# A change to a kernel

A Trainium2 kernel in raw Bass. Each change is traced through the code before it is run; then its result is given, and at the end why.

## The inputs

The reference program's inputs, by name, type and shape:

~~~text
x: float32 [50000, 96]
src: int32 [50000]
dst: int32 [50000]
edge_attr_32: float32 [50000, 32]
L0_gnn_W: float32 [96, 96]
L0_gnn_b: float32 [96]
L1_gnn_W1_msg: float32 [96, 96]
L1_gnn_W1_edge: float32 [32, 96]
L1_gnn_W1_root: float32 [96, 96]
L1_gnn_b1: float32 [96]
L1_gnn_W2_msg: float32 [96, 96]
L1_gnn_W2_edge: float32 [32, 96]
L1_gnn_W2_root: float32 [96, 96]
L1_gnn_b2: float32 [96]
L2_gnn_W: float32 [96, 96]
L2_gnn_b: float32 [96]
L3_gnn_W: float32 [96, 96]
L3_gnn_att_src: float32 [96]
L3_gnn_att_dst: float32 [96]
L3_gnn_bias: float32 [96]
~~~

## The kernel

This version passes the check below. Parts that the changes do not touch are left out, as marked.

~~~python
import numpy as np
import concourse.bass as bass
from concourse import mybir
from contextlib import ExitStack
F32 = mybir.dt.float32
I32 = mybir.dt.int32
F16 = mybir.dt.float16
ALU = mybir.AluOpType
ACT = mybir.ActivationFunctionType
D = 96
DE = 32
Q = 8
# ... lines 13 to 17 left out
NCH = K // Q
# ... lines 19 to 21 left out
COUNT, ROW = D, D + 1
# ... lines 23 to 29 left out
assert N_NODES == N_EDGES and NCH * Q == K and K < 1 << BITS
# ... lines 31 to 39 left out
def tiles(c):
    return Q if c < NCH else 1
def cols(c):
    return slice(c * Q, c * Q + tiles(c))
def rows(table, c):
    if c < NCH:
        return table[0:EP, :].rearrange("(p k) d -> p k d", p=128)[:, c * Q:(c + 1) * Q, :]
    return table[EP:TR, :].rearrange("(p k) d -> p k d", k=1)
STARTS = [b * Q for b in range(NCH - 1)] + [K - 8, K - 4, K - 2, K, K + 1]
NL = len(STARTS) - 2
def width(c):
    return STARTS[c + 1] - STARTS[c]
def span(c):
    return slice(STARTS[c], STARTS[c + 1])
def part_of(table, c):
    if c < NL:
        return table[0:EP, :].rearrange("(p k) d -> p k d", p=128)[:, span(c), :]
    return table[EP:TR, :].rearrange("(p k) d -> p k d", k=1)
def place(G, c):
    slot, first = STARTS[c] // Q % G.shape[1], STARTS[c] % Q
    return G[:, slot, first:first + width(c), :]
def fours(c):
    return sum((width(i) + 3) // 4 for i in range(c))
class Landed:
    def __init__(self, k, name, slots):
        self.slots = [k.sem(f"{name}_gathered{s}") for s in range(slots)]
        self.late = [k.sem(f"{name}_late{c}") for c in range(NCH, NL)]
    def of(self, c):
# ... lines 68 to 73 stand in the diff
    return sum(STARTS[c] // Q % slots == s for c in range(NL))
def rounds(n, s, of):
    return (n - s + of - 1) // of
def clear(sp, sems):
    numbers = sorted(s.num for s in sems)
    firsts = [n for n in numbers if n - 1 not in numbers]
    lasts = [n for n in numbers if n + 1 not in numbers]
    for first, last in zip(firsts, lasts):
        sp.sem_clear(range(first, last + 1))
def turn(pe, psum, tile_of, n, ident):
    for q in range(n):
        last = pe.transpose(psum[0:D, q * 128:(q + 1) * 128], tile_of(q), ident[:, :])
# ... lines 86 to 98 left out
def norm_stats(dve, tile_of, n, st, mv, u, done):
# ... lines 100 to 103 left out
        last = dve.bn_aggr(mv[:, u, q, :], st[:, q, :])
    last.then_inc(done, 1)
def norm_shift(dve, mv, rstd, shift, u, n, done):
    dve.scalar_tensor_tensor(shift[:, u, 0:n], mv[:, u, 0:n, 0], -1.0, rstd[:, u, 0:n],
                             ALU.mult, ALU.mult).then_inc(done, 1)
def norm_apply(act, tile_of, out_of, rstd, shift, u, n):
    for q in range(n):
        last = act.activation(out_of(q), tile_of(q), ACT.Identity, bias=shift[:, u, q:q + 1],
                              scale=rstd[:, u, q:q + 1])
    return last
def segment_kernel(nc, x, src_k, dst_ext, dst_before, starts, edge_k, W0, b0, W1m, W1e, W1r, b1, W2m, W2e, W2r, b2,
                   Wg, bg, Wa, att, ba, out):
    ctx = ExitStack()
    with ctx:
        def sb(name, shape, dt=F32):
            return ctx.enter_context(nc.sbuf_tensor(name, shape, dt))
        def sem(name):
            return ctx.enter_context(nc.semaphore(name))
# ... lines 122 to 131 left out
        first, second, third, fourth, fifth = (ctx.enter_context(Stage(nc)) for _ in range(5))
        k.ident = sb("ident", [128, 128])
        k.before = sb("before", [128, 128])
# ... lines 135 to 147 left out
        k.restart = sb("restart", [128, K])
        k.carry_from = sb("carry_from", [128, 128])
        k.carry_into = sb("carry_into", [128, 128])
        k.through = sb("through", [D, 128])
# ... lines 152 to 156 left out
        numbering(nc, k, first, src_k, dst_ext)
        k.O = sb("O", [128, K + 1, D])
        entry(nc, k, first, x, dst_before, starts, xs, b0)
        layer0(nc, k, second, first, xs, h0, t1, r1, W0, W1m, W1r, b1)
        first.close()
        layer1(nc, k, third, second, "a", t1, r1, h1, edge_k, W1e, (t2, r2), (W2m, W2r, b2))
        second.close()
        layer1(nc, k, fourth, third, "b", t2, r2, h1b, edge_k, W2e, (t3,), None)
        k.own = sb("own", [128, K + 1, 2])
        third.close()
        layer2(nc, k, fifth, fourth, t3, h2, t4, Wg, bg, Wa, att, ba)
        fourth.close()
        layer3(nc, k, fifth, t4, h3, out)
def numbering(nc, k, stage, src_k, dst_ext):
    EXACT = 3
    ctx = ExitStack()
    with ctx:
        def sb(name, shape, dt=F32):
            return ctx.enter_context(nc.sbuf_tensor("nu_" + name, shape, dt))
        def ps(name):
            return ctx.enter_context(nc.psum_tensor("nu_" + name, [128, 512], F32))
# ... lines 178 to 181 left out
        last = sb("last", [128, K])
# ... lines 183 to 213 left out
        W = sb("W", [128, 2, 912])
        part = sb("part", [128, 656])
        E = sb("E", [128, 2, K])
# ... lines 217 to 233 left out
        flat = lambda at: dst_ext[at:at + EP].rearrange("(p j) -> p j", p=128)
# ... lines 235 to 241 left out
        def _(pool):
# ... lines 243 to 252 left out
            pool.memset(k.before[:, :], 1.0).then_inc(zeroed, 1)
            pool.memset(k.ident[:, :], 0.0).then_inc(zeroed, 1)
            pool.memset(ones[:, :], 1.0).then_inc(consts, 1)
            pool.wait_ge(zeroed, 2)
            pool.affine_select(out=k.before[:, :], in_=k.before[:, :], compare_op=ALU.is_gt, fill=0.0,
                               base=0, pattern=[[1, 128]], channel_multiplier=-1).then_inc(consts, 1)
            pool.affine_select(out=k.ident[:, :], in_=k.ident[:, :], compare_op=ALU.not_equal, fill=1.0,
                               base=0, pattern=[[-1, 128]], channel_multiplier=1).then_inc(consts, 1)
        @block.vector
        def _(dve):
# ... lines 263 to 290 left out
            def window_bits():
# ... lines 292 to 295 left out
                dve.tensor_scalar(q0_diag[:, :], k.ident[:, :], q0[:, 0:1], None, ALU.mult).then_inc(diagonal, 1)
# ... lines 297 to 307 left out
            def compress(b):
                step, a, z = 1 << b, amount[:, b % 2, :], amount[:, (b + 1) % 2, :]
# ... lines 310 to 315 left out
                dve.tensor_tensor(z[:, 0:K - step], z[:, 0:K - step], moving[:, step:K], ALU.bitwise_or)
                dve.drain()
            for c in range(NCH):
# ... lines 319 to 333 left out
            dve.wait_ge(tallied, NCH)
# ... lines 335 to 351 left out
            for i, b in enumerate(reversed(range(BITS))):
                step, n, a, z = 1 << b, K + (1 << b) - 1, W[:, i % 2, :], W[:, (i + 1) % 2, :]
                dve.tensor_scalar(part[:, 0:n], a[:, step:step + n], bit[:, 0, b:b + 1], None, ALU.mult)
                dve.drain()
                dve.scalar_tensor_tensor(z[:, 0:n], a[:, 0:n], bit[:, 1, b:b + 1], part[:, 0:n],
                                         ALU.mult, ALU.add)
                dve.drain()
            dve.tensor_copy(E[:, 0, :], W[:, BITS % 2, 0:K])
            dve.drain()
            for i, b in enumerate(reversed(range(BITS))):
                step, a, z = 1 << b, E[:, i % 2, :], E[:, (i + 1) % 2, :]
                dve.tensor_copy(z, a)
                dve.drain()
                dve.copy_predicated(z[:, step:K], moved[:, b, step:K], a[:, 0:K - step])
                dve.drain()
            dve.copy_predicated(E[:, BITS % 2, :], lasti[:, :], k.dstf[:, :])
            dve.drain()
            dve.tensor_copy(k.nidx[:, 0:K], E[:, BITS % 2, :])
            dve.tensor_copy(k.nidx[:, FIX:FIX + 1], k.dstf[:, 0:1])
        @block.scalar
        def _(act):
            act.wait_ge(consts, 8)
            act.wait_ge(keyed, 1)
            for c in range(NCH):
# ... lines 376 to 384 left out
        def _(pe):
            pe.wait_ge(consts, 8)
            pe.wait_ge(totals, 1)
            pe.matmul(psO[:, 0:1], k.before[:, :], upto[:, K - 1:K], start=True, stop=True).then_inc(offsets, 1)
            pe.wait_ge(diagonal, 1)
            pe.matmul(psQ[:, 0:128], ones[:, :], q0_diag[:, :], start=True, stop=True).then_inc(spread_q, 1)
            for c in range(NCH):
                pe.wait_ge(hot_ready, c + 1)
                for q in range(EXACT):
                    pe.matmul(psC[:, 0:K], hot_hi[:, c % 2, q, :], hot_lo[:, c % 2, q, :],
                              start=c + q == 0, stop=c == NCH - 1 and q == EXACT - 1)
                pe.wait_ge(upto_ready, c + 1)
                for q in range(EXACT, Q):
                    done = pe.matmul(psU[:, 0:K], hot_hi[:, c % 2, q, :], hot_lo[:, c % 2, q, :],
                                     start=c == 0 and q == EXACT, stop=c == NCH - 1 and q == Q - 1)
                done.then_inc(tallied, 1)
            pe.wait_ge(row_sums, 1)
            pe.matmul(psO[:, 1:2], k.before[:, :], summed[:, K - 1:K], start=True, stop=True).then_inc(row_offs, 1)
# ... lines 403 to 405 left out
def entry(nc, k, stage, x, dst_before, starts, xs, b0):
    RING = 8
    HOT = 4
    NHOT = K // HOT
    YRING = 4
    HELD_BACK = NCH - 7
    ctx = ExitStack()
    with ctx:
        def sb(name, shape, dt=F32):
            return ctx.enter_context(nc.sbuf_tensor("en_" + name, shape, dt))
        def ps(name, banks=1):
            return ctx.enter_context(nc.psum_tensor("en_" + name, [128, banks * 512], F32))
# ... lines 418 to 429 left out
        after = sb("after", [128, 128])
# ... lines 431 to 436 left out
        halves = lambda at, n: spare[:, at // 2:(at + n) // 2].bitcast(F16)
        width = 2 * HOT * K
# ... lines 439 to 466 left out
        def _(sp):
# ... lines 468 to 471 left out
            def load(c):
                u = c % YRING
                if c >= YRING:
                    sp.wait_ge(x_out[u], 16 * (c // YRING))
                sp.dma_start(y[:, u, :, 0:D], rows(x, c)).then_inc(x_in[u], 16)
            for c in range(YRING - 1):
                load(c)
            for c in range(NCH):
# ... lines 480 to 482 left out
                if c + YRING - 1 < NCH:
                    load(c + YRING - 1)
            for u in range(YRING):
                sp.wait_ge(x_out[u], 16 * rounds(NCH, u, YRING))
        @block.gpsimd
        def _(pool):
# ... lines 489 to 492 left out
            for c in range(NCH + 1):
# ... lines 494 to 498 left out
                for q in range(tiles(c)):
                    at = c * Q + q
                    pool.indirect_dma_start(k.O[:, at, :], None, x,
                                            bass.IndirectOffsetOnAxis(k.nidx[:, at:at + 1], 0))\
                        .then_inc(placed[c % RING], 16)
        @block.vector
        def _(dve):
# ... lines 506 to 524 left out
            dve.tensor_scalar(k.restart[:, :], k.cont[:, :], -1.0, BIG, ALU.add, ALU.mult)
# ... lines 526 to 544 left out
            for c in range(NHOT + 1):
                u, n = c % 2, HOT if c < NHOT else 1
                at = slice(c * HOT, c * HOT + n)
                alike = lambda keys: (k.iota_hi[:, :].unsqueeze(1).to_broadcast([128, n, 128]),
                                      keys[:, at].unsqueeze(2).to_broadcast([128, n, 128]), ALU.is_equal)
# ... lines 550 to 561 left out
                at = slice(c * HOT, c * HOT + n) if c < NHOT else slice(0, 1)
                dve.tensor_tensor(hot_hi_k[:, u, 0:n, :], hot_hi[:, u, 0:n, :],
                                  column[:, at].unsqueeze(2).to_broadcast([128, n, 128]), ALU.mult)\
# ... lines 565 to 580 left out
            for c in range(NCH + 1):
                if c < NCH:
# ... lines 583 to 591 left out
            dve.scalar_tensor_tensor(k.carry_from[:, :], ends[:, 0, :], k.dstf[:, K - 1:K], k.before[:, :],
# ... lines 593 to 607 left out
        def _(act):
# ... lines 609 to 626 left out
            for c in range(NCH):
# ... lines 628 to 632 left out
        def _(pe):
            for c in range(NHOT + 1):
                u, n = c % 2, HOT if c < NHOT else 1
                first, final = c == 0, c == NHOT
                if c < NHOT:
                    pe.wait_ge(s_hot, c + 1)
                    pe.wait_ge(s_signs, c + 1)
                    for q in range(HOT):
                        done = pe.matmul(psS[:, 0:K], hot_s_hi[:, u, q, :], hot_s_lo[:, u, q, :],
                                         start=c + q == 0, stop=c * HOT + q == K - 1)
                    done.then_inc(s_tallied, 1)
                pe.wait_ge(weighted_p, c + 1)
                pe.wait_ge(weighted_k, c + 1)
                for q in range(n):
                    pe.matmul(psA[:, 0:K], hot_hi_p[:, u, q, :], hot_lo[:, u, q, :], start=first and q == 0, stop=final)
                for q in range(n):
                    done = pe.matmul(psB[:, 0:K], hot_hi_k[:, u, q, :], hot_lo[:, u, q, :],
                                     start=first and q == 0, stop=final)
                done.then_inc(tallied, 1)
def layer0(nc, k, stage, old, xs, hist, t1, r1, W0, Wm, Wr, b):
    SLOTS = 4
    HALF = Q // 2
    ctx = ExitStack()
    with ctx:
        def sb(name, shape, dt=F32):
            return ctx.enter_context(nc.sbuf_tensor("l0_" + name, shape, dt))
        def ps(name, banks):
            return ctx.enter_context(nc.psum_tensor("l0_" + name, [128, banks * 512], F32))
# ... lines 661 to 664 left out
        G = sb("G", [128, SLOTS, Q, YW])
# ... lines 666 to 680 left out
        kept = [sem(f"kept{s}") for s in range(SLOTS)]
        headed = k.sem("l0_headed")
        ready = sem("ready")
        chained = sem("chained")
# ... lines 685 to 701 left out
        LAST = NL + 2
        block = ctx.enter_context(nc.Block())
        @block.sync
        def _(sp):
            clear(sp, old.sems)
            sp.dma_start(w0[:, :], W0).then_inc(weights, 16)
            sp.dma_start(w[0:D, 0:D], Wm).then_inc(weights, 16)
# ... lines 709 to 715 stand in the diff
                if c >= 0:
                    u, n = c % 2, width(c)
                    sp.wait_ge(taken, c + 1)
                    sp.dma_start(part_of(t1, c), tr_out[:, u, 0:n, 0:D]).then_inc(stored[u], 16)
                    sp.dma_start(part_of(r1, c), tr_out[:, u, 0:n, D:2 * D]).then_inc(stored[u], 16)
            for u in range(2):
                sp.wait_ge(stored[u], 32 * rounds(NL + 1, u, 2))
        @block.gpsimd
        def _(pool):
            for c in range(NL):
                s = c % SLOTS
                if SLOTS <= c < NCH:
                    pool.wait_ge(turned_s, fours(c - SLOTS + 1))
                    pool.wait_ge(counted, c - SLOTS + 1)
                    pool.wait_ge(chained, c - SLOTS + 2)
                    pool.wait_ge(kept[s], 16 * (c // SLOTS))
                for q in range(width(c)):
                    at = STARTS[c] + q
                    pool.indirect_dma_start(tile(c)[:, q, :], None, xs,
                                            bass.IndirectOffsetOnAxis(k.src[:, at:at + 1], 0))\
                        .then_inc(gathered.of(c), 16)
            for s in range(SLOTS):
                pool.wait_ge(kept[s], 16 * kept_in(s, SLOTS))
            pool.indirect_dma_start(F[:, 0, :], None, hist, bass.IndirectOffsetOnAxis(k.hrow[:, 0:1], 0))\
                .then_inc(headed, 16)
        @block.vector
        def _(dve):
            dve.memset(w[D:D + 1, 0:D], 0.0)
            dve.memset(xT[D:D + 1, :, :], 1.0).then_inc(ready, 1)
            def chain(c):
                dve.wait_ge(gathered.of(c), gathered.by(c))
                S = tile(c)
                dve.tensor_copy(k.src[:, span(c)], S[:, :, ROW])
                dve.drain()
                for q in range(width(c)):
                    at = STARTS[c] + q
                    if at:
                        before = S[:, q - 1, 0:ROW] if q else tile(c - 1)[:, width(c - 1) - 1, 0:ROW]
                        done = dve.scalar_tensor_tensor(S[:, q, 0:ROW], before, k.cont[:, at:at + 1],
                                                        S[:, q, 0:ROW], ALU.mult, ALU.add)
                        if q < width(c) - 1:
                            dve.drain()
                done.then_inc(chained, 1)
            def close():
                dve.wait_ge(carried, 1)
                dve.wait_ge(headed, 16)
                dve.tensor_tensor(F[:, 0, 0:ROW], F[:, 0, 0:ROW], sums, ALU.add).then_inc(chained, 1)
            def join(c):
# ... lines 764 to 771 left out
                for q in range(n):
                    at = STARTS[c] + q
                    last = dve.scalar_tensor_tensor(k.O[:, at, :], N[:, q, 0:D], inv[:, c % 4, q:q + 1],
                                                    k.O[:, at, :], ALU.mult, ALU.add)
                last.then_inc(joined, 1)
                dve.drain()
                norm_stats(dve, lambda q: k.O[:, STARTS[c] + q, :], n, st, mv, u, measured)
            def factors(c):
                u, n = c % 2, width(c)
                dve.wait_ge(rooted, c + 1)
                dve.reciprocal(rstd[:, u, 0:n], rstd[:, u, 0:n])
# ... lines 783 to 790 stand in the diff
                if t == NL:
                    close()
        @block.scalar
        def _(act):
            def count(c):
                act.wait_ge(chained, c + 1)
# ... lines 797 to 803 left out
            def apply(c):
                act.wait_ge(factored, c + 1)
                own = lambda q: k.O[:, STARTS[c] + q, :]
                norm_apply(act, own, own, rstd, shift, c % 2, width(c)).then_inc(normed, 1)
            def copy(c, i, psum, to, turned, multiplied, copied):
                part = parts(c)[i]
                lanes = slice(part[0] * 128, (part[-1] + 1) * 128)
                act.wait_ge(turned, fours(c) + i + 1)
                if c >= 2:
                    act.wait_ge(multiplied, c - 1)
                act.activation(to[0:D, c % 2, lanes], psum[0:D, 0:len(part) * 128], ACT.Copy).then_inc(copied, 1)
# ... lines 815 to 847 left out
        def _(pe):
            pe.wait_ge(ready, 1)
            pe.wait_ge(weights, 64)
            def turn_half(c, i, psum, tile_of, copied, turned):
                part = parts(c)[i]
                if c + i:
                    pe.wait_ge(copied, fours(c) + i)
                turn(pe, psum, lambda q: tile_of(part[q]), len(part), k.ident).then_inc(turned, 1)
            def turn_s(c, i):
                pe.wait_ge(chained, c + 1)
                turn_half(c, i, psS, lambda q: tile(c)[:, q, 0:D], copied_s, turned_s)
            def turn_x(c, i):
                pe.wait_ge(normed, c + 1)
                turn_half(c, i, psX, lambda q: k.O[:, STARTS[c] + q, :], copied_x, turned_x)
            def mix(c):
                pe.wait_ge(copied_s, fours(c + 1))
# ... lines 864 to 868 left out
            def multiply(c):
                pe.wait_ge(copied_x, fours(c + 1))
# ... lines 871 to 892 left out
def layer1(nc, k, stage, old, name, table, root_rows, hist, edge_k, We, to, node):
    first = name == "a"
    SLOTS = 4
    HELD = 3
    ctx = ExitStack()
    with ctx:
        def sb(tag, shape, dt=F32):
            return ctx.enter_context(nc.sbuf_tensor(f"l1{name}_{tag}", shape, dt))
        def ps(tag, banks):
            return ctx.enter_context(nc.psum_tensor(f"l1{name}_{tag}", [128, banks * 512], F32))
        def sem(tag):
            return stage.sem(f"l1{name}_{tag}")
        we = sb("we", [DE, D])
        G = sb("G", [128, SLOTS, Q, D])
        F = sb("F", [128, 1, D])
        R = sb("R", [128, HELD, Q, D])
        edge = sb("edge", [DE, 2, Q // 2 * 128])
        chain_in = sb("chain_in", [D, 128])
        chain_out = sb("chain_out", [D, 129])
        if first:
# ... lines 913 to 926 left out
        WAYS = 1 if first else 2
        psE = [ps(f"psE{u}", 2) for u in range(WAYS)]
        E = [half[:, :].rearrange("p (q d) -> p q d", q=Q) for half in psE]
# ... lines 930 to 932 left out
        kept = [sem(f"kept{s}") for s in range(SLOTS)]
        edge_in = [sem(f"edge_in{u}") for u in range(2)]
        rows_in = [sem(f"rows_in{s}") for s in range(HELD)]
        headed = k.sem(f"l1{name}_headed")
        edged = sem("edged")
        if first:
            added = sem("added")
        chained = sem("chained")
# ... lines 941 to 943 left out
        joined = sem("joined")
        stored = [sem(f"stored{u}") for u in range(2)]
        if first:
            turned, copied, multiplied = sem("turned"), sem("copied"), sem("multiplied")
            taken_t, taken_r = sem("taken_t"), sem("taken_r")
        else:
# ... lines 950 to 956 stand in the diff
        def _(sp):
            clear(sp, old.sems)
            sp.dma_start(we[:, :], We).then_inc(weights, 16)
            if first:
                Wm, Wr, b = node
                sp.dma_start(w[0:D, 0:D], Wm).then_inc(weights, 16)
# ... lines 963 to 974 stand in the diff
            def store(c):
                u, n = c % 2, width(c)
                if first:
                    sp.wait_ge(taken_t, c + 1)
                    sp.dma_start(part_of(to[0], c), t_out[:, u, 0:n, :]).then_inc(stored[u], 16)
                    sp.wait_ge(taken_r, c + 1)
                    sp.dma_start(part_of(to[1], c), r_out[:, u, 0:n, :]).then_inc(stored[u], 16)
# ... lines 982 to 994 stand in the diff
                sp.wait_ge(stored[u], (32 if first else 16) * rounds(NL + 1, u, 2))
        @block.gpsimd
        def _(pool):
            for c in range(NL):
                s = c % SLOTS
                if SLOTS <= c < NCH:
                    pool.wait_ge(joined, c - SLOTS + 1)
                    pool.wait_ge(chained, c - SLOTS + 2)
                    pool.wait_ge(kept[s], 16 * (c // SLOTS))
                for q in range(width(c)):
                    at = STARTS[c] + q
                    pool.indirect_dma_start(tile(c)[:, q, :], None, table,
                                            bass.IndirectOffsetOnAxis(k.src[:, at:at + 1], 0))\
                        .then_inc(gathered.of(c), 16)
            for s in range(SLOTS):
                pool.wait_ge(kept[s], 16 * kept_in(s, SLOTS))
            pool.indirect_dma_start(F[:, 0, :], None, hist, bass.IndirectOffsetOnAxis(k.hrow[:, 0:1], 0))\
                .then_inc(headed, 16)
        @block.vector
        def _(dve):
            if first:
                dve.memset(w[D:D + 1, 0:D], 0.0)
                dve.memset(xT[D:D + 1, :], 1.0)
# ... lines 1018 to 1039 stand in the diff
                done.then_inc(chained, 1)
            def close():
                dve.wait_ge(ends_turned, 1)
                dve.tensor_copy(chain_in[:, :], psE[0][0:D, 0:128])
                dve.drain()
                dve.tensor_tensor_scan(chain_out[:, 1:129], k.through[:, :], chain_in[:, :], 0.0, ALU.add, ALU.max)\
                   .then_inc(ends_chained, 1)
                dve.wait_ge(carried, 1)
                dve.wait_ge(headed, 16)
                dve.scalar_tensor_tensor(F[:, 0, :], psE[0][:, 512:512 + D], k.no_carry[:, 0:1], F[:, 0, :],
                                         ALU.add, ALU.max)
                dve.drain()
            def join(c):
# ... lines 1053 to 1056 left out
                if c < NL:
                    for q in range(n):
                        at = STARTS[c] + q
                        last = dve.scalar_tensor_tensor(R[:, s, q, :], tile(c)[:, q, :], k.lastok[:, at:at + 1],
# ... lines 1061 to 1064 left out
                if first:
                    dve.scalar_tensor_tensor(r, r, LEAK, r, ALU.mult, ALU.max).then_inc(joined, 1)
                else:
# ... lines 1068 to 1071 left out
                    norm_stats(dve, lambda q: k.O[:, STARTS[c] + q, :], n, st, mv, c % 2, measured)
            def factors(c):
                dve.wait_ge(rooted, c + 1)
                norm_shift(dve, mv, rstd, shift, c % 2, width(c), factored)
            def weigh(c):
                u, n = c % 2, width(c)
                dve.wait_ge(exped, c + 1)
# ... lines 1079 to 1086 stand in the diff
                    weigh(t - 1)
                if t == NL:
# ... lines 1089 to 1094 stand in the diff
        def _(act):
            if not first:
                act.preload_act_table_set("natural_log_exp_and_others")
            act.wait_ge(ready, 1)
            def copy(c):
                act.wait_ge(turned, c + 1)
                if c >= 1:
# ... lines 1102 to 1116 left out
            def apply(c):
                u, n = c % 2, width(c)
                act.wait_ge(factored, c + 1)
                own = lambda q: k.O[:, STARTS[c] + q, :]
# ... lines 1121 to 1129 left out
            for t in range(LAST + 1):
                if first:
                    if t >= 1:
                        take(t - 1)
                    if t < NL + 1:
                        copy(t)
                elif t >= 1:
                    root(t - 1)
                    apply(t - 1)
        @block.tensor
        def _(pe):
# ... lines 1141 to 1162 stand in the diff
                pe.wait_ge(chained, NL)
                pe.transpose(psE[0][0:D, 0:128], tile(NL - 1)[:, width(NL - 1) - 1, :], k.ident[:, :]).then_inc(ends_turned, 1)
                pe.wait_ge(ends_chained, 1)
                pe.transpose(psE[0][:, 512:512 + D], chain_out[:, 0:128], k.ident[0:D, 0:D]).then_inc(carried, 1)
            def turn_rows(c):
                pe.wait_ge(joined, c + 1)
                if c >= 1:
                    pe.wait_ge(copied, c)
                turn(pe, psT, lambda q: R[:, c % HELD, q, :], width(c), k.ident).then_inc(turned, 1)
            def multiply(c):
                pe.wait_ge(copied, c + 1)
                if c >= 1:
                    pe.wait_ge(taken_r, c)
                for q in range(width(c)):
                    last = pe.matmul(P[:, q, 0:2 * D], xT[:, q * 128:(q + 1) * 128], w[:, :], start=True, stop=True)
                last.then_inc(multiplied, 1)
            edges(0)
# ... lines 1180 to 1187 stand in the diff
                    turn_rows(t)
def layer2(nc, k, stage, old, table, hist, t4, Wg, bg, Wa, att, ba):
    SLOTS = 3
    W2 = 2 * D
    ctx = ExitStack()
    with ctx:
        def sb(name, shape, dt=F32):
            return ctx.enter_context(nc.sbuf_tensor("l2_" + name, shape, dt))
        def ps(name, banks):
            return ctx.enter_context(nc.psum_tensor("l2_" + name, [128, banks * 512], F32))
# ... lines 1198 to 1203 left out
        G = sb("G", [128, SLOTS, Q, W2])
# ... lines 1205 to 1229 left out
        kept = [sem(f"kept{s}") for s in range(SLOTS)]
        headed = k.sem("l2_headed")
        chained = sem("chained")
# ... lines 1233 to 1239 left out
        added = sem("added")
        measured = sem("measured")
        rooted = sem("rooted")
        factored = sem("factored")
        normed = sem("normed")
        turned_x = sem("turned_x")
        copied_x = sem("copied_x")
        multiplied = sem("multiplied")
        taken = sem("taken")
# ... lines 1249 to 1255 stand in the diff
        def _(sp):
            clear(sp, old.sems)
            sp.dma_start(wg[0:D, :], Wg).then_inc(weights, 16)
            sp.dma_start(wg[D:D + 1, :], bg).then_inc(weights, 16)
            sp.dma_start(w4[0:D, 0:D], Wa).then_inc(weights, 16)
            sp.dma_start(att_in[:, :], att).then_inc(weights, 16)
# ... lines 1262 to 1270 stand in the diff
                    sp.dma_start(part_of(t4, c), t_out[:, u, 0:n, :]).then_inc(stored[u], 16)
            for u in range(2):
                sp.wait_ge(stored[u], 16 * rounds(NL + 1, u, 2))
        @block.gpsimd
        def _(pool):
            for c in range(NL):
                s = c % SLOTS
                if SLOTS <= c < NCH:
                    pool.wait_ge(joined, c - SLOTS + 1)
                    pool.wait_ge(kept[s], 16 * (c // SLOTS))
                for q in range(width(c)):
                    at = STARTS[c] + q
                    pool.indirect_dma_start(tile(c)[:, q, :], None, table,
                                            bass.IndirectOffsetOnAxis(k.src[:, at:at + 1], 0))\
                        .then_inc(gathered.of(c), 16)
            for s in range(SLOTS):
                pool.wait_ge(kept[s], 16 * kept_in(s, SLOTS))
            pool.indirect_dma_start(F[:, 0, :], None, hist, bass.IndirectOffsetOnAxis(k.hrow[:, 0:1], 0))\
                .then_inc(headed, 16)
        @block.vector
        def _(dve):
# ... lines 1292 to 1298 left out
            def chain(c):
                S = tile(c)
                dve.wait_ge(gathered.of(c), gathered.by(c))
                dve.drain()
                for q in range(width(c)):
                    at = STARTS[c] + q
                    if at:
                        before = S[:, q - 1, :] if q else tile(c - 1)[:, width(c - 1) - 1, :]
                        done = dve.scalar_tensor_tensor(S[:, q, :], before, k.cont[:, at:at + 1], S[:, q, :],
                                                        ALU.mult, ALU.add)
                        if q < width(c) - 1:
                            dve.drain()
                done.then_inc(chained, 1)
            def close():
                dve.wait_ge(carried, 1)
                dve.tensor_copy(carry[:, :], sums).then_inc(copied, 1)
                dve.wait_ge(headed, 16)
                dve.drain()
                dve.tensor_tensor(F[:, 0, :], F[:, 0, :], carry[:, :], ALU.add).then_inc(chained, 1)
            def join(c):
# ... lines 1319 to 1323 left out
                if c < NL:
                    for q in range(n):
                        at = STARTS[c] + q
                        last = dve.scalar_tensor_tensor(inv[:, u, q, :], inv[:, u, q, :], k.lastok[:, at:at + 1],
                                                        k.O[:, at, :], ALU.mult, ALU.add)
# ... lines 1329 to 1331 left out
            def measure(c):
                u, n = c % 2, width(c)
                dve.wait_ge(mixed, c + 1)
                dve.tensor_tensor(k.O[:, span(c), :], k.O[:, span(c), :], N[:, 0:n, 0:D], ALU.add).then_inc(added, 1)
                dve.drain()
                norm_stats(dve, lambda q: k.O[:, STARTS[c] + q, :], n, st, mv, u, measured)
            def factors(c):
                dve.wait_ge(rooted, c + 1)
                norm_shift(dve, mv, rstd, shift, c % 2, width(c), factored)
            def take_own(c):
                dve.wait_ge(taken, c + 1)
                dve.tensor_copy(k.own[:, span(c), :], t_out[:, c % 2, 0:width(c), D:D + 2]).then_inc(taken_own, 1)
            for t in range(LAST + 1):
                for c in due(t - 4, LATE):
# ... lines 1346 to 1355 stand in the diff
        def _(act):
            def invert(c):
                u, n = c % 2, width(c)
                v = inv[:, u, 0:n, :]
                act.wait_ge(chained, c + 1)
                if c >= 2:
# ... lines 1362 to 1376 left out
            def apply(c):
                act.wait_ge(factored, c + 1)
                own = lambda q: k.O[:, STARTS[c] + q, :]
# ... lines 1380 to 1396 left out
            for t in range(LAST + 1):
                for c in due(t - 2, LATE):
                    copy_v(c)
                for c in due(t - 6, LATE):
                    take(c)
                for c in due(t - 5, LATE):
                    copy_x(c)
                for c in due(t - 4, LATE):
                    apply(c)
                for c in due(t - 3, LATE):
                    root(c)
                for c in due(t, LATE):
                    invert(c)
        @block.tensor
        def _(pe):
            pe.wait_ge(weights, 80)
            pe.wait_ge(ready, 2)
            pe.transpose(psT[0:D, 0:D], w4[0:D, 0:D], k.ident[0:D, 0:D]).then_inc(set_up, 1)
# ... lines 1415 to 1417 left out
            def turn_v(c):
# ... lines 1419 to 1421 left out
                turn(pe, psT, lambda q: inv[:, c % 2, q, :], width(c), k.ident).then_inc(turned_v, 1)
            def mix(c):
                pe.wait_ge(copied_v, c + 1)
                if c >= 1:
                    pe.wait_ge(added, c)
# ... lines 1427 to 1429 left out
            def turn_x(c):
# ... lines 1431 to 1433 left out
                turn(pe, psX, lambda q: k.O[:, STARTS[c] + q, :], width(c), k.ident).then_inc(turned_x, 1)
# ... lines 1435 to 1443 left out
            for t in range(LAST + 1):
                for c in due(t - 2, LATE):
                    mix(c)
                for c in due(t - 5, LATE):
                    multiply(c)
                for c in due(t - 4, LATE):
# ... lines 1450 to 1456 stand in the diff
    SLOTS = 4
    W3 = D + 1
    SCORE, TOP = D, D + 1
    ctx = ExitStack()
    with ctx:
        def sb(name, shape, dt=F32):
            return ctx.enter_context(nc.sbuf_tensor("l3_" + name, shape, dt))
        def ps(name):
            return ctx.enter_context(nc.psum_tensor("l3_" + name, [128, 512], F32))
        def sem(name):
            return stage.sem("l3_" + name)
        G = sb("G", [128, SLOTS, Q, YW])
# ... lines 1469 to 1495 left out
        kept = [sem(f"kept{s}") for s in range(SLOTS)]
# ... lines 1497 to 1503 left out
        chained = sem("chained")
# ... lines 1505 to 1524 left out
        def _(sp):
            for t in range(NL + 2):
                if t < NL + 1:
                    if t >= 2:
                        sp.wait_ge(mixed, t - 1)
                    sp.dma_start(H[:, t % 2, 0:width(t), :], part_of(t4, t)).then_inc(rows_in[t % 2], 16)
                c = t - 1
                if 0 <= c < NL:
                    sp.wait_ge(chained, c + 1)
                    sp.dma_start(part_of(hist, c), tile(c)).then_inc(kept[STARTS[c] // Q % SLOTS], 16)
        @block.gpsimd
        def _(pool):
            def gather(c):
                s = c % SLOTS
                if SLOTS <= c < NCH:
                    pool.wait_ge(joined, c - SLOTS + 1)
                    pool.wait_ge(chained, c - SLOTS + 2)
                    pool.wait_ge(kept[s], 16 * (c // SLOTS))
                for q in range(width(c)):
                    at = STARTS[c] + q
                    pool.indirect_dma_start(tile(c)[:, q, :], None, t4,
                                            bass.IndirectOffsetOnAxis(k.src[:, at:at + 1], 0))\
                        .then_inc(gathered.of(c), 16)
            def head():
                for s in range(SLOTS):
                    pool.wait_ge(kept[s], 16 * kept_in(s, SLOTS))
                pool.indirect_dma_start(F[:, 0, :], None, hist, bass.IndirectOffsetOnAxis(k.hrow[:, 0:1], 0))\
                    .then_inc(headed, 16)
            def scatter(c):
                u = c % 2
                pool.wait_ge(normed, c + 1)
                for q in range(width(c)):
                    at = STARTS[c] + q
                    pool.indirect_dma_start(out, bass.IndirectOffsetOnAxis(k.nidx[:, at:at + 1], 0),
                                            k.O[:, at, :], None, bounds_check=NP - 1,
                                            oob_is_err=False).then_inc(scattered[u], 16)
            for t in range(NL + 3):
                for c in range(NCH - 1, NL) if t == NCH - 1 else range(t, min(t + 1, NCH - 1)):
# ... lines 1563 to 1570 left out
        def _(dve):
# ... lines 1572 to 1587 left out
            def score(c):
                u, at, n = c % 2, STARTS[c], width(c)
                S = tile(c)
                before, now = top[:, at:at + n], top[:, at + 1:at + n + 1]
                if c >= 2:
                    dve.wait_ge(exped, c - 1)
                dve.wait_ge(gathered.of(c), gathered.by(c))
                dve.tensor_tensor(e[:, 0:n], S[:, :, SCORE], to_score[:, span(c)], ALU.add)
# ... lines 1596 to 1598 left out
                dve.tensor_tensor_scan(now, k.restart[:, span(c)], e[:, 0:n], top[:, at:at + 1], ALU.add, ALU.max)
                dve.drain()
                dve.tensor_tensor(dd[:, u, 0, 0:n], before, now, ALU.subtract)
                dve.tensor_tensor(dd[:, u, 1, 0:n], e[:, 0:n], now, ALU.subtract)
                dve.tensor_tensor(dd[:, u, 2, 0:n], now, not_last[:, span(c)], ALU.add)
                dve.tensor_copy(S[:, :, TOP], now)
                dve.memset(S[:, :, SCORE], 1.0)
                dve.drain()
                dve.tensor_tensor(dd[:, u, 0, 0:n], dd[:, u, 0, 0:n], k.restart[:, span(c)], ALU.add)
# ... lines 1608 to 1615 left out
            def chain(c):
                S, u = tile(c), c % 2
                dve.wait_ge(scaled, c + 1)
                for q in range(width(c)):
                    if c or q:
                        before = S[:, q - 1, 0:W3] if q else tile(c - 1)[:, width(c - 1) - 1, 0:W3]
                        done = dve.scalar_tensor_tensor(S[:, q, 0:W3], before, ex[:, u, 0, q:q + 1], S[:, q, 0:W3],
                                                        ALU.mult, ALU.add)
                        dve.drain()
                done.then_inc(chained, 1)
            def close_score():
                dve.tensor_scalar(diag[:, :], k.ident[:, :], top[:, K:K + 1], None, ALU.mult).then_inc(diagonal, 1)
# ... lines 1628 to 1642 left out
            def close():
                dve.wait_ge(turned, 1)
                dve.tensor_copy(XT[:, :], psX[:, 0:128]).then_inc(copied, 1)
                dve.wait_ge(carried, 1)
                dve.wait_ge(exped, NL + 1)
                dve.scalar_tensor_tensor(F[:, 0, 0:W3], F[:, 0, 0:W3], diag[:, 0:1], psF[:, 0:W3],
                                         ALU.mult, ALU.add).then_inc(chained, 1)
                dve.drain()
# ... lines 1651 to 1681 left out
            for t in range(LAST + 1):
# ... lines 1683 to 1687 left out
                if t < NL:
                    chain(t)
                if t == NL:
                    close_score()
                    close()
# ... lines 1693 to 1696 left out
        def _(act):
# ... lines 1698 to 1708 left out
            def close():
                u = NL % 2
                act.wait_ge(maxed, 1)
                act.activation(X[:, :], X[:, :], ACT.Exp, bias=fixed_top[:, 2:3]).then_inc(weighted, 1)
                act.activation(diag[:, 0:1], fixed_top[:, 3:4], ACT.Exp)
                act.wait_ge(scored, NL + 1)
                act.wait_ge(weighed, NL - 1)
                act.activation(ex[:, u, 2:4, 0:1], dd[:, u, 2:4, 0:1], ACT.Exp).then_inc(exped, 1)
# ... lines 1717 to 1733 left out
            def apply(c):
                u, n = c % 2, width(c)
                act.wait_ge(factored, c + 1)
                norm_apply(act, lambda q: e_out[:, c % 3, q, :], lambda q: k.O[:, STARTS[c] + q, :], rstd, shift, u, n)\
                    .then_inc(normed, 1)
            for t in range(LAST + 1):
# ... lines 1740 to 1744 left out
                if t == NL:
                    close()
# ... lines 1747 to 1750 left out
        def _(pe):
# ... lines 1752 to 1756 left out
            pe.transpose(psX[:, 0:128], X[:, :], k.ident[:, :]).then_inc(turned, 1)
            pe.wait_ge(copied, 1)
            pe.wait_ge(chained, NL)
            pe.matmul(psF[:, 0:W3], XT[:, :], tile(NL - 1)[:, width(NL - 1) - 1, 0:W3], start=True, stop=True)\
              .then_inc(carried, 1)
def kernel(**inputs):
# ... lines 1763 to 1773 left out
    by_tile = lambda a: a.reshape(128, NCH, Q, -1).transpose(1, 3, 2, 0).reshape(NCH, -1, Q * 128)
# ... lines 1775 to 1784 left out
    args = [put("x_pad", x), put("src_k", src.reshape(128, K)), put("dst_ext", dst_ext),
            put("dst_before", dst_ext[0:EP:K].reshape(128, 1)), put("starts", starts), put("edge_k", by_tile(attr))]
# ... lines 1787 to 1792 left out
~~~

## The check

Each version is built for the chip and then run in the instruction-level simulator with its race detector on. The run must end, and the outputs must be finite and agree with the reference within bounds. A version can fail by a data race, a semaphore race, a deadlock, NaN or inf, wrong values, a read of memory that it has not written, or a refusal by the build. The simulator fills memory that was never written with NaN and refuses most reads of bytes that still belong to an earlier tile. The race detector takes semaphore waits and drains, with what follows from them, as order. Queue order serves between TensorE's matmuls and transposes, except in the row-tile case below; on another engine it does not order a compute instruction's write after an earlier compute instruction's read, whatever the distance. It also counts as data races, when nothing orders them, two engines on one PSUM bank and 32-partition quadrant, reads included; two matmuls from different row tiles of one tiling mode into one bank and quadrant; and two Pool instructions in which different Q7 cores both read or both write the same 16 partitions, the cores being counted from each operand's start partition. A wait on an engine's compute instruction covers its earlier compute instructions. Most reads of SBUF or PSUM bytes last written under another tensor's name are refused, padding included.

## Change 1, to the kernel above

~~~diff
--- before.py
+++ after.py
@@ -68,6 +68,8 @@
         return self.slots[c % len(self.slots)] if c < NCH else self.late[c - NCH]
     def by(self, c):
         return 16 * (c // len(self.slots) * Q + width(c)) if c < NCH else 16 * width(c)
+def entering(step):
+    return range(NCH - 1, NL) if step == NCH - 1 else range(step, min(step + 1, NCH - 1))
 def due(step, late):
     return [step] if 0 <= step < NL else [NL] if step == NL + late else []
 def kept_in(s, slots):
@@ -709,7 +711,7 @@
             sp.dma_start(w[0:D, D:2 * D], Wr).then_inc(weights, 16)
             sp.dma_start(w[D:D + 1, D:2 * D], b).then_inc(weights, 16)
             for t in range(LAST + 1):
-                for h in range(NCH, NL) if t == NCH else range(t, min(t + 1, NCH)):
+                for h in entering(t):
                     sp.wait_ge(chained, h + 1)
                     sp.dma_start(part_of(hist, h), tile(h)).then_inc(kept[STARTS[h] // Q % SLOTS], 16)
                 c = t - 2
@@ -783,8 +785,8 @@
                 dve.drain()
                 norm_shift(dve, mv, rstd, shift, u, n, factored)
             for t in range(LAST + 1):
-                if t < NL:
-                    chain(t)
+                for c in entering(t):
+                    chain(c)
                 if 1 <= t < NL + 2:
                     join(t - 1)
                     factors(t - 1)
@@ -950,7 +952,7 @@
             measured, rooted, factored, normed = sem("measured"), sem("rooted"), sem("factored"), sem("normed")
             relued, exped, weighted = sem("relued"), sem("exped"), sem("weighted")
         tile = lambda c: place(G, c) if c < NL else F[:, :, :]
-        pieces = [(a, min(4, STARTS[c + 1] - a)) for c in range(NL) for a in range(STARTS[c], STARTS[c + 1], 4)]
+        V = lambda c: E[STARTS[c] // Q % WAYS][:, STARTS[c] % Q:STARTS[c] % Q + width(c), 0:D]
         LAST = NL + 1
         block = ctx.enter_context(nc.Block())
         @block.sync
@@ -963,12 +965,10 @@
                 sp.dma_start(w[0:D, D:2 * D], Wr).then_inc(weights, 16)
                 sp.dma_start(w[D:D + 1, D:2 * D], b).then_inc(weights, 16)
             def load(c):
-                for p in range(fours(c), fours(c + 1)) if c < NL else []:
-                    a, n = pieces[p]
-                    if p >= 2:
-                        sp.wait_ge(edged, p - 1)
-                    sp.dma_start(edge[:, p % 2, 0:n * 128], edge_k[a // Q][:, a % Q * 128:(a % Q + n) * 128])\
-                        .then_inc(edge_in[p % 2], 16)
+                for h in range(2) if c < NCH else []:
+                    if c >= 1:
+                        sp.wait_ge(edged, 2 * (c - 1) + h + 1)
+                    sp.dma_start(edge[:, h, :], edge_k[c][:, h * 512:(h + 1) * 512]).then_inc(edge_in[h], 16)
                 if c >= HELD:
                     sp.wait_ge(turned if first else joined, c - HELD + 1)
                 sp.dma_start(R[:, c % HELD, 0:width(c), :], part_of(root_rows, c)).then_inc(rows_in[c % HELD], 16)
@@ -982,13 +982,20 @@
                 else:
                     sp.wait_ge(weighted, c + 1)
                     sp.dma_start(part_of(to[0], c), t_out[:, u, 0:n, :]).then_inc(stored[u], 16)
+            def keep(h):
+                sp.wait_ge(chained, h + 1)
+                sp.dma_start(part_of(hist, h), tile(h)).then_inc(kept[STARTS[h] // Q % SLOTS], 16)
             load(0)
             for t in range(LAST + 1):
-                if t + 1 <= NL:
+                if t < NCH:
                     load(t + 1)
-                for h in range(NCH, NL) if t == NCH else range(t, min(t + 1, NCH)):
-                    sp.wait_ge(chained, h + 1)
-                    sp.dma_start(part_of(hist, h), tile(h)).then_inc(kept[STARTS[h] // Q % SLOTS], 16)
+                    keep(t)
+                if t == NCH - 1:
+                    load(NL - 1)
+                    for c in range(NCH, NL):
+                        keep(c)
+                if t == NCH:
+                    load(NL)
                 if t >= 1:
                     store(t - 1)
             for u in range(2):
@@ -1018,22 +1025,22 @@
             dve.memset(chain_out[:, 0:1], 0.0).then_inc(ready, 1)
             def chain(c):
                 S = tile(c)
-                V = S if first else E[c % WAYS][:, :, 0:D]
+                by = S if first else V(c)
                 if first:
                     dve.wait_ge(gathered.of(c), gathered.by(c))
-                dve.wait_ge(edged, fours(c + 1))
+                dve.wait_ge(edged, fours(c + 1 if c < NCH else NL))
                 if first:
-                    dve.tensor_tensor(S, S, E[0][:, 0:width(c), 0:D], ALU.add).then_inc(added, 1)
+                    dve.tensor_tensor(S, S, V(c), ALU.add).then_inc(added, 1)
                     dve.drain()
                 else:
                     if c == 0:
-                        dve.tensor_copy(S[:, 0, :], V[:, 0, :])
+                        dve.tensor_copy(S[:, 0, :], by[:, 0, :])
                     dve.drain()
                 for q in range(width(c)):
                     at = STARTS[c] + q
                     if at:
                         before = S[:, q - 1, :] if q else tile(c - 1)[:, width(c - 1) - 1, :]
-                        done = dve.scalar_tensor_tensor(S[:, q, :], before, k.restart[:, at:at + 1], V[:, q, :],
+                        done = dve.scalar_tensor_tensor(S[:, q, :], before, k.restart[:, at:at + 1], by[:, q, :],
                                                         ALU.add, ALU.max)
                         if q < width(c) - 1:
                             dve.drain()
@@ -1079,8 +1086,11 @@
                 dve.scalar_tensor_tensor(t_out[:, u, 0:n, D:2 * D], m[:, 0:n, :], MSG_EPS, t_out[:, u, 0:n, 0:D],
                                          ALU.add, ALU.mult).then_inc(weighted, 1)
             for t in range(LAST + 1):
-                if t < NL:
+                if t < NCH:
                     chain(t)
+                if not first and t == NCH - 1:
+                    for c in range(NCH, NL):
+                        chain(c)
                 if not first and t >= 1:
                     factors(t - 1)
                 if not first and t >= NL:
@@ -1089,6 +1099,9 @@
                     close()
                 if t < NL + 1:
                     join(t)
+                if first and t == NCH - 1:
+                    for c in range(NCH, NL):
+                        chain(c)
                 if not first and 1 <= t < NL:
                     weigh(t - 1)
         @block.scalar
@@ -1141,22 +1154,22 @@
             pe.wait_ge(weights, 64 if first else 16)
             pe.wait_ge(ready, 1)
             def edges(c):
-                u = c % WAYS
                 if first:
-                    if c >= 1:
+                    if 1 <= c < NCH:
                         pe.wait_ge(added, c)
                 else:
-                    if c >= WAYS:
+                    if WAYS <= c < NCH:
                         pe.wait_ge(chained, c - WAYS + 1)
                     pe.wait_ge(gathered.of(c), gathered.by(c))
-                for p in range(fours(c), fours(c + 1)):
-                    a, n = pieces[p][0] - STARTS[c], pieces[p][1]
+                for a in range(0, width(c), 4):
+                    n, at = min(4, width(c) - a), STARTS[c] % Q + a
                     if not first:
-                        pe.matmul(E[u][:, a:a + n, 0:D], k.ident[:, :], tile(c)[:, a:a + n, :], start=True, stop=False,
+                        pe.matmul(V(c)[:, a:a + n, :], k.ident[:, :], tile(c)[:, a:a + n, :], start=True, stop=False,
                                   skip_group_check=True)
-                    pe.wait_ge(edge_in[p % 2], 16 * (p // 2 + 1))
+                    pe.wait_ge(edge_in[at // 4], 16 * (STARTS[c] // Q + 1))
                     for i in range(n):
-                        last = pe.matmul(E[u][:, a + i, 0:D], edge[:, p % 2, i * 128:(i + 1) * 128], we[:, :],
+                        part = edge[:, at // 4, (at % 4 + i) * 128:(at % 4 + i + 1) * 128]
+                        last = pe.matmul(V(c)[:, a + i, :], part, we[:, :],
                                          start=first, stop=True, skip_group_check=not first)
                     last.then_inc(edged, 1)
             def close():
@@ -1180,8 +1193,8 @@
             for t in range(LAST + 1):
                 if first and t >= 1:
                     multiply(t - 1)
-                if t + 1 < NL:
-                    edges(t + 1)
+                for c in entering(t + 1):
+                    edges(c)
                 if t == NL:
                     close()
                 if first and t < NL + 1:
@@ -1249,7 +1262,7 @@
         taken_own = sem("taken_own")
         stored = [sem(f"stored{u}") for u in range(2)]
         tile = lambda c: place(G, c) if c < NL else F[:, :, :]
-        LATE = 3
+        LATE = 0
         LAST = NL + LATE + 6
         block = ctx.enter_context(nc.Block())
         @block.sync
@@ -1262,9 +1275,9 @@
             sp.wait_ge(ready, 1)
             sp.dma_start(w4[D:D + 1, 0:D], ba).then_inc(weights, 16)
             for t in range(LAST + 1):
-                if t < NL:
-                    sp.wait_ge(chained, t + 1)
-                    sp.dma_start(part_of(hist, t), tile(t)).then_inc(kept[STARTS[t] // Q % SLOTS], 16)
+                for h in entering(t):
+                    sp.wait_ge(chained, h + 1)
+                    sp.dma_start(part_of(hist, h), tile(h)).then_inc(kept[STARTS[h] // Q % SLOTS], 16)
                 for c in due(t - 6, LATE):
                     u, n = c % 2, width(c)
                     sp.wait_ge(taken, c + 1)
@@ -1346,10 +1359,12 @@
                     factors(c)
                 for c in due(t - 3, LATE):
                     measure(c)
-                for c in due(t, LATE):
-                    chain(c) if c < NL else close()
+                for c in entering(t):
+                    chain(c)
                 for c in due(t - 1, LATE):
                     join(c)
+                if t == NL:
+                    close()
                 for c in due(t - 6, LATE):
                     take_own(c)
         @block.scalar
@@ -1450,7 +1465,8 @@
                     turn_x(c)
                 for c in due(t - 1, LATE):
                     turn_v(c)
-                if t == NL:
+                if t == NCH:
+                    pe.wait_ge(chained, NL)
                     pe.matmul(sums, k.carry_from[:, :], tile(NL - 1)[:, width(NL - 1) - 1, :], start=True, stop=True)\
                       .then_inc(carried, 1)
 def layer3(nc, k, stage, t4, hist, out):
~~~

### Trace

1. Hunks in order.
- `entering(step)`: new helper; chunks NCH-1..NL-1 all enter at step NCH-1.
- layer0 SP: `hist` stores follow `entering`; `chained`, `kept`.
- layer0 DVE: `chain` follows `entering`; G, `k.src`, `chained`.
- layer1: `pieces` replaced by `V(c)`, a view of psE by block and column.
- layer1 SP `load`: edge halves once per block; `edged`, `edge_in`.
- layer1 SP loop: `keep`, new order of `load`, `keep`, `store`.
- layer1 DVE `chain`: reads `V(c)`, new `edged` target; late chains moved.
- layer1 PE `edges`: waits restricted to c < NCH, writes `V(c)`, runs by `entering(t + 1)`.
- layer2: `LATE = 0`; SP stores and DVE chains by `entering`; `close` after `join`; the `sums` matmul moves to `t == NCH` behind `chained >= NL`.

2. Numbers. Write N for NCH. STARTS has (N-1)+5 entries, so NL = N+2. Chunks 0..N-2 have width 8; N-1 has width 4 at column 0, N width 2 at column 4, N+1 width 2 at column 6, all three in one G slot; chunk NL has width 1. `fours(N-1)` = 2N-2, `fours(N)` = 2N-1, `fours(NL)` = 2N+1. `entering(t)` is empty from t = N.

3. layer0. Does an early `chain(N)` or `chain(N+1)` wait on something issued behind it? Each waits only on `gathered.of(c)`; the Pool waits apply for `SLOTS <= c < NCH`, so late gathers add no wait of their own to those of chunk N-1, which stand ahead of them on Pool. `chained` counts in the same order as before, with `close` at NL+1. `chain(N)` reads the last tile of N-1, ordered by the `dve.drain()` after its `tensor_copy`. SP at t = N-1 waits for `chained` N..N+2 before the store of N-3; DVE reaches those chains after `factors(N-3)` and needs no store later than before. This order closes.

4. layer1 edge loads. `load(c)` half h waits `edged >= 2(c-1)+h+1`, the piece that last read that half, since chunk c-1 ≤ N-2 gives two increments. PE waits `edge_in[at // 4] >= 16 * (STARTS[c] // Q + 1)`: N-1 uses half 0, N and N+1 half 1, all at 16N, matching N loads per half. For N+1, `at % 4 + i` = 2,3, columns 256..512 of half 1, in bounds. A reload waits on `edged`, which follows PE's wait on the earlier value, so each `edge_in` target is met by one count.

5. layer1 PSUM. psE is 1024 fp32 over q = 8, 128 per tile: tiles 0-3 in bank 0, 4-7 in bank 1. N-1 uses bank 0; N and N+1 share bank 1. Can DVE read bank 1 while PE writes it? Late chains wait `edged >= fours(NL)` = 2N+1, the last piece. `chain(N-1)` waits 2N-1 and reads bank 0 only, while PE writes bank 1. Write after read: pass "a" `edges(N-1)` waits `added >= N-1`, the add of N-2 over both banks; `edges(N)` follows it on PE. Pass "b" waits `chained >= N-2`, the last reader of that way. For accumulation in "b": the Trainium skill page "PSUM — Partial Sum Buffer" states that a first matmul clears the written bits of the bank but keeps the data. The group of N is complete before the identity matmul of N+1 clears bank 1, so N's values survive, and N+1 adds onto its own freshly set bits.

6. layer1 PE `close` writes psE[0] banks 0 and 1 after `chained >= NL`, which covers all chain reads of psE.

7. layer1 SP order. Loads 0..N, then `load(NL-1)` at t = N-1, `load(NL)` at t = N: every chunk once. `load(N+1)` waits `turned`/`joined >= N-1`, i.e. chunk N-2, and sits before `store(N-2)`. In "a", `turn_rows(N-2)` needs `join(N-2)` and `copied`, and stores up to N-3 are already issued. `keep(N)` needs the late chains, which DVE runs after `join(N-1)`; that join needs `load(N-1)`, issued earlier. In "b" the late chains precede `join(N-1)`. `load(NL)` waits chunk N-1, reachable. Slot reuse of R mod 3 keeps its wait. PE issues `edges(N-1..N+1)` at t = N-2, needing `added >= N-1` and half loads issued at SP t = N-2, before `turn_rows(N-2)`; no cycle. In "a" the late chain's opening add reads S and `V(c)`, then drains, which orders the read of the previous chunk's last tile.

8. layer2 `chained`. DVE increments N..N+2 at t = N-1, and `close` NL+1 at t = NL. PE at t = N waits `chained >= NL` before reading `tile(NL-1)`; closed for G. G reuse: Pool waits `joined` and `kept` unchanged, with SLOTS = 3; the overwrite of slot c-3 against `chain(c-2)` reading its last tile is covered because `join(c-3)` follows `chain(c-2)` on DVE in the new order also.

9. layer2 deadlock with `LATE = 0`. DVE at t = NL: `factors(N-2)`, `measure(N-1)`, `join(N+1)`, `close`, `take_own(N-4)`. `close` waits `carried` (PE step N: `mix(N-2)`, `multiply(N-5)`, `turn_x(N-4)`, `turn_v(N-1)`; these need `join(N-1)` at DVE step N, earlier) and `headed` (Pool, after all `kept`, SP step N-1). ACT at t = NL runs `invert(NL)` last, waiting `chained >= NL+1`; DVE's step NL needs `invert(N+1)` from ACT step N+1 and `mixed` for N-1 from PE step N+1. `invert(NL)` with `c >= 2` waits on chunk N's `turn_v`, issued at PE step N+1, which needs `copy_v(N-1)` from ACT step N+1, ahead of it. No cycle in the printed lines.

10. layer2 `sums` bank. Suspicion: the matmul now runs two steps earlier, while `sums` stays live until DVE's `tensor_copy(carry[:, :], sums)` at t = NL. If `sums` shares storage or a bank with N, psT or psX, then `mix(N-1)` at PE step N+1 or a DVE/ACT read could clash. The definition of `sums` and the PSUM tensors stands in lines 1198-1229, left out. The printed lines give one hint: the former matmul at `t == NL` carried no wait on any PSUM reader while `measure`, `copy_x` and `copy_v` were active on those tensors, which suggests a bank of its own, unless left-out waits order it. The `copied` increment in `close` has no printed waiter; a PE wait on it could lie in lines 1419-1443, also left out.

11. layer2 slots mod 2 for chunk NL. With LATE = 0 it follows N+1 at the ordinary distance; printed waits (`added >= c`, `c >= 2` guards) are count-based and hold for any pacing. `invert(c)` in earlier position reads finished chains through `chained >= c+1`. DVE `close` reads F after `headed`, drains, then adds.

12. Weighing. No certain fault shows in the printed lines. The riskiest new accesses are the bank-1 reads of the late layer1 chains, closed by `fours(c + 1 if c < NCH else NL)`, and the early `sums` matmul, closed for G by `pe.wait_ge(chained, NL)` but resting on unseen PSUM layout. The remaining risk is a race or a cycle through omitted waits in layer2. The forecast is a pass.

Verdict before the run: it passes the check (chance of passing: 66 in 100).

### Result

The version passed the check. It also gave the right result on a Trainium2 chip.

## Why change 1 passed

A near version failed with a data race:

~~~text
PsumBankConflict: PSUM bank conflict (core 0): DVE READ(l1a_psE0) and the earlier PE WRITE(l1a_psE0) both use PSUM bank 7, partitions 0-31, and nothing orders them: the earlier instruction is PE instruction #4292 and engine DVE is only synchronized with PE instructions through #4290.
Prior Instruction I-19844 :  PE Matmult out=[dt.float32@l1a_psE0_set+896:[[1024, 128], [1, 96]]] in=[dt.float32@l1a_we_set:[[96, 32], [1, 96]], dt.float32@l1a_edge_set+896:[[1024, 32], [1, 128]]] start_tensor_calc=True stop_tensor_calc=True tile_size=(32, 128) tile_position=(0, 0)  update:S[l1a_edged]++1
[cut]
~~~

From that version to this one:

~~~diff
--- before.py
+++ after.py
@@ -1029,5 +1029,5 @@
                 if first:
                     dve.wait_ge(gathered.of(c), gathered.by(c))
-                dve.wait_ge(edged, fours(c + 1))
+                dve.wait_ge(edged, fours(c + 1 if c < NCH else NL))
                 if first:
                     dve.tensor_tensor(S, S, V(c), ALU.add).then_inc(added, 1)
~~~

The tightest place is the read of `V(c)` by the late chains in layer1. `E` splits the 1024 fp32 of `psE` into 8 tiles of 128, so tiles 4-7 fill the second bank. Chunk NCH holds tiles 4-5 and chunk NCH+1 tiles 6-7, and `entering(t + 1)` makes PE issue their `edges` back to back with no wait on `added` between them.

The rule is in the check's text and in the Trainium skill page "PSUM — Partial Sum Buffer": two engines must not be on one bank and 32-partition quadrant unordered, even at different columns; the page reports error status 1004 and wrong reads on trn2.

With `fours(c + 1)`, `chain(NCH)` waits for 2·NCH, its own piece only. The message names I-19844, output offset 896 = 7·128, tile 7: the last matmul of chunk NCH+1, which increments `l1a_edged`. DVE is ordered through #4290, two matmuls short of #4292, which is the width of that chunk; the changed line alters the wait of `chain(NCH)` alone, so the reader is the add in `chain(NCH)`. `fours(c + 1 if c < NCH else NL)` raises the wait to 2·NCH+1 and covers both. Before the change, `pe.wait_ge(added, c)` on every chunk after the first kept a chunk's matmuls behind the add of the chunk before it. No chip run of the near version is shown.

The trace in hindsight. The forecast was right. Step 5 decided it: chunks N and N+1 share a bank, and the wait `edged >= fours(NL)` = 2N+1 covers the last piece, the very line that the near version lacks. One sentence of step 11 is false in its order: the layer2 `close` waits on `headed`, drains, and reads F only in the add; the forecast does not depend on it. Step 10 rested on the left-out definition of `sums` and inferred a bank of its own; steps 9 and 11 took the waits inside `invert`, `join` and `turn_v` of layer2 from left-out lines, as step 7 did for `join` of layer1. The pass settles, for the checker, that the early `sums` matmul and `LATE = 0` give no race or cycle; it does not show the PSUM layout.

To carry over. When a change packs several chunks into columns of one PSUM tensor and drops PE's wait between them, map each chunk to its bank and check that the reader's wait covers the last matmul into that bank, not merely the reader's own columns.
